# Moving the bulk loads and the main output store from the sync queue to the GpSimd DMA queue, with separate completion semaphores for the two output stores

A Trainium2 kernel in raw Bass, reviewed for correctness before it was run.

## The reference

~~~python
import numpy as np
import jax
import jax.numpy as jnp
def _softmax(x, axis=-1):
    return jax.nn.softmax(x, axis=axis)
def _gelu(x):
    return jax.nn.gelu(x, approximate=True)
def _silu(x):
    return jax.nn.silu(x)
def _sigmoid(x):
    return jax.nn.sigmoid(x)
def _layernorm(x, axis=-1, eps=1e-05):
    m = jnp.mean(x, axis=axis, keepdims=True)
    v = jnp.var(x, axis=axis, keepdims=True)
    return (x - m) / jnp.sqrt(v + eps)
def _scatter_add(tgt, idx, src, axis=0):
    return tgt.at[idx].add(src)
def _segment_sum(src, seg, n):
    return jax.ops.segment_sum(src, seg, n)
kernel_name = 'mk_adj_resnorm_d1_adj_r2_59a106'
def setup_inputs(seed: int=0):
    np.random.seed(seed)
    _w = jnp.asarray
    def _rec_inputs():
        import jax
        import jax.numpy as jnp
        _gk = jax.random.key(seed)
        x = -0.000929 + 1 * jax.random.normal(jax.random.fold_in(_gk, 1), (8192, 64), jnp.float32)
        _a = jax.random.bernoulli(jax.random.fold_in(_gk, 2), 0.000488281, (8192, 8192))
        _a = jnp.logical_or(_a, jnp.swapaxes(_a, -1, -2))
        _a = jnp.logical_or(_a, jnp.eye(8192, dtype=bool))
        _af = _a.astype(jnp.float32)
        _af = _af * jax.random.uniform(jax.random.fold_in(_gk, 3), (8192, 8192), jnp.float32, 0.05, 6.10351e-05)
        adj = _af
        return (x, adj)
    x, adj = _rec_inputs()
    def _L0_gnn_setup():
        import jax, jax.numpy as jnp
        import numpy as np
        N, D = (8192, 64)
        key = jax.random.key(seed)
        k1, k2, k3, k4 = jax.random.split(key, 4)
        X = jax.random.normal(k1, (N, D), dtype=jnp.float32)
        A_hat = jax.random.uniform(k2, (N, N), dtype=jnp.float32) / N
        w = jax.random.uniform(k3, (N,), dtype=jnp.float32)
        W_agg = jax.random.normal(k4, (D, D), dtype=jnp.float32) * (1.0 / np.sqrt(D))
        return {'X': X, 'A_hat': A_hat, 'w': w, 'W_agg': W_agg}
    _L0_gnn_all = _L0_gnn_setup()
    _L0_gnn_in = {k: v for k, v in _L0_gnn_all.items() if k in ('w', 'W_agg')}
    del _L0_gnn_all
    return {'x': x, 'adj': adj, 'L0_gnn_w': _L0_gnn_in['w'], 'L0_gnn_W_agg': _L0_gnn_in['W_agg']}
def reference(x, adj, L0_gnn_w, L0_gnn_W_agg):
    import jax
    import jax.numpy as jnp
    def _L0_gnn_ref(X, A_hat, w, W_agg):
        import jax, jax.numpy as jnp
        import numpy as np
        N, D = (8192, 64)
        agg = A_hat @ (X @ W_agg)
        aggregated_term = w[:, None] * jax.nn.relu(agg)
        residual_term = (1.0 - w)[:, None] * X
        return aggregated_term + residual_term
    x = _layernorm(x + _L0_gnn_ref(x, adj, L0_gnn_w, L0_gnn_W_agg), axis=-1)
    return x
_drawn_inputs = setup_inputs
def setup_inputs(seed=0):
    import zlib
    import numpy as np
    out = dict(_drawn_inputs(seed))
    spreads = {}
    factors = {}
    for name, (base, spread) in spreads.items():
        noise = np.random.default_rng([zlib.crc32(name.encode()), seed]).standard_normal(out[name].shape)
        drawn = base * np.exp(spread * noise) if base else spread * noise
        out[name] = jnp.asarray(drawn.astype(out[name].dtype))
    for name, factor in factors.items():
        out[name] = (out[name] * factor).astype(out[name].dtype)
    return out
~~~

## The kernel before

This version passed the check below.

~~~python
import concourse.bass as bass
from concourse import mybir
from contextlib import ExitStack
P = 128
D = 64
EPS = 1e-5
HALVES = 1
MAIN_SLOTS = 4
MID_SLOTS = 3
LAST_SLOTS = 1
SUB = 64
MAIN_LOADS = (22, 22, 20)
MID_LOADS = (16, 12, 12, 8, 8, 4, 2, 2)
LAST_LOADS = (10, 12, 12, 10, 7, 5, 4, 2, 2)
def gnn_residual_layernorm(nc, x, adj_main, adj_mid, adj_last, w, w_agg, out):
    fp32 = mybir.dt.float32
    ALU = mybir.AluOpType
    ACT = mybir.ActivationFunctionType
    AX = mybir.AxisListType
    T = x.shape[0] // P
    G = adj_main.shape[0]
    MID, LAST = G, G + 1
    MID_T0 = G * MAIN_SLOTS
    LAST_T0 = MID_T0 + MID_SLOTS
    COLS, MID_COLS = MAIN_SLOTS * P, MID_SLOTS * P
    C = len(MAIN_LOADS)
    SLOT = max(MAIN_LOADS) * COLS
    LAST_AT = T * MID_COLS
    assert SUB == T == sum(MAIN_LOADS) == sum(MID_LOADS) == sum(LAST_LOADS) and LAST_T0 + LAST_SLOTS == T
    assert LAST_AT + T * P <= C * SLOT and LAST_AT > (C - 1) * SLOT
    DVE_PRE = 2
    DVE_GROUP, VAR_STEP = 7, 6
    LAST_STEP0 = DVE_PRE + LAST * DVE_GROUP
    LAST_VAR_STEP = 4
    ctx = ExitStack()
    with ctx:
        def sb(name, shape):
            return ctx.enter_context(nc.sbuf_tensor(name, shape, fp32))
        def psum(name, shape):
            return ctx.enter_context(nc.psum_tensor(name, shape, fp32))
        def sem(name):
            return ctx.enter_context(nc.semaphore(name))
        ring = sb("ring", [P, C * SLOT])
        x_sb = sb("x_sb", [P, T, D])
        res = sb("res", [P, T, D])
        w_sb = sb("w_sb", [P, T])
        two_minus_w = sb("two_minus_w", [P, T])
        wagg2 = sb("wagg2", [P, D])
        eps = sb("eps", [P, 1])
        aggT = sb("aggT", [P, COLS])
        y = sb("y", [P, MAIN_SLOTS, D])
        sq = sb("sq", [P, MAIN_SLOTS, D])
        rowsum = sb("rowsum", [P, MAIN_SLOTS])
        varsum = sb("varsum", [P, MAIN_SLOTS])
        std = sb("std", [P, MAIN_SLOTS])
        rstd = sb("rstd", [P, MAIN_SLOTS])
        y_last = sb("y_last", [P, D])
        rstd_last = sb("rstd_last", [P, 1])
        std_last = sb("std_last", [P, 1])
        stats = sb("stats", [P, 6])
        mv = sb("mv", [P, 2])
        bank = psum("bank", [P, 8, 512])
        acc = bank[:, 0]
        mid_acc = bank[:, 1, 0:MID_COLS]
        last_acc = bank[:, 2, 0:P]
        rows_ps = bank[:, 3, 0:MAIN_SLOTS * D]
        mid_rows = bank[:, 4, 0:MID_SLOTS * D]
        last_rows = bank[:, 5, 0:D]
        loaded = [sem(f"loaded{c}") for c in range(C)]
        mid_loaded = [sem(f"mid_loaded{k}") for k in range(len(MID_LOADS))]
        last_loaded = [sem(f"last_loaded{k}") for k in range(len(LAST_LOADS))]
        slot_free = sem("slot_free")
        x_in, w_in, wagg_in = sem("x_in"), sem("w_in"), sem("wagg_in")
        eps_ready = sem("eps_ready")
        mid_done, last_done = sem("mid_done"), sem("last_done")
        agg_copied = sem("agg_copied")
        rows_done = sem("rows_done")
        dve_step = sem("dve_step")
        std_ready = sem("std_ready")
        out_ready = sem("out_ready")
        stored = sem("stored")
        out_rows = out.rearrange("(p t) d -> p t d", p=P)
        block = ctx.enter_context(nc.Block())
        @block.sync
        def _(sp):
            sp.dma_start(x_sb[:], x.rearrange("(p t) d -> p t d", p=P)).then_inc(x_in, 16)
            sp.dma_start(w_sb[:], w.rearrange("(p t) -> p t", p=P)).then_inc(w_in, 16)
            def main_load(c, load):
                j, n = sum(MAIN_LOADS[:c]), MAIN_LOADS[c]
                sp.dma_start(ring[:, c * SLOT:c * SLOT + n * COLS], load[:, :, j:j + n].rearrange("o q s n -> (o q) (s n)")
                             ).then_inc(loaded[c], 16)
            for c in range(C):
                main_load(c, adj_main[0:1, 0])
            with sp.Fori(1, G) as g:
                for c in range(C):
                    sp.wait_ge(slot_free, g * C + (c + 1 - C))
                    main_load(c, adj_main[bass.ds(g, 1), 0])
            j, freed = 0, 0
            for k, n in enumerate(MID_LOADS):
                while freed * SLOT < (j + n) * MID_COLS:
                    freed += 1
                    sp.wait_ge(slot_free, (G - 1) * C + freed)
                sp.dma_start(ring[:, j * MID_COLS:(j + n) * MID_COLS],
                             adj_mid[0, :, j:j + n].rearrange("q s n -> q (s n)")).then_inc(mid_loaded[k], 16)
                j += n
            sp.wait_ge(slot_free, G * C)
            j = 0
            for k, n in enumerate(LAST_LOADS):
                sp.dma_start(ring[:, LAST_AT + j * P:LAST_AT + (j + n) * P],
                             adj_last[:, j:j + n].rearrange("q s n -> q (s n)")).then_inc(last_loaded[k], 16)
                j += n
            sp.wait_ge(out_ready, LAST)
            sp.dma_start(out_rows[:, 0:LAST_T0], res[:, 0:LAST_T0]).then_inc(stored, 16)
        @block.gpsimd
        def _(pool):
            nc.gpsimd.memset(eps[:], EPS).then_inc(eps_ready, 1)
        @block.tensor
        def _(pe):
            pe.wait_ge(x_in, 16)
            pe.wait_ge(wagg_in, 32)
            def contract(into, at, cols, j0, n):
                for s in range(n):
                    j = j0 + s
                    last = nc.tensor.matmul(into[j % 2 * D:(j % 2 + 1) * D, 0:cols], x_sb[:, j],
                                            ring[:, at + s * cols:at + (s + 1) * cols], start=j < 2, stop=j >= T - 2)
                return last
            def turn_back(rows, n, copied):
                pe.wait_ge(agg_copied, copied)
                for i in range(n):
                    last = nc.tensor.matmul(rows[:, i * D:(i + 1) * D], aggT[:, i * P:(i + 1) * P], wagg2[:], start=True, stop=True)
                last.then_inc(rows_done, 1)
            with pe.Fori(0, G) as g:
                for c in range(C):
                    pe.wait_ge(loaded[c], g * 16 + 16)
                    contract(acc, c * SLOT, COLS, sum(MAIN_LOADS[:c]), MAIN_LOADS[c]).then_inc(slot_free, 1)
                pe.wait_ge(dve_step, g * DVE_GROUP + DVE_PRE)
                turn_back(rows_ps, MAIN_SLOTS, g + 1)
            j = 0
            for k, n in enumerate(MID_LOADS):
                pe.wait_ge(mid_loaded[k], 16)
                last = contract(mid_acc, j * MID_COLS, MID_COLS, j, n)
                j += n
            last.then_inc(mid_done, 1)
            turn_back(mid_rows, MID_SLOTS, MID + 1)
            j = 0
            for k, n in enumerate(LAST_LOADS):
                pe.wait_ge(last_loaded[k], 16)
                last = contract(last_acc, LAST_AT + j * P, P, j, n)
                j += n
            last.then_inc(last_done, 1)
            turn_back(last_rows, LAST_SLOTS, LAST + 1)
        @block.scalar
        def _(act):
            for h in range(2):
                act.dma_start(wagg2[h * D:(h + 1) * D, :], w_agg).then_inc(wagg_in, 16)
            nc.scalar.preload_act_table_set("sqrt_and_others")
            act.wait_ge(eps_ready, 1)
            def std_of(out_std, var, scale, var_step):
                act.wait_ge(dve_step, var_step)
                nc.scalar.activation(out_std, var, ACT.Sqrt, bias=eps[:, 0:1], scale=scale).then_inc(std_ready, 1)
            with act.Fori(0, G) as g:
                act.wait_ge(slot_free, g * C + C)
                nc.scalar.copy(aggT[:], acc).then_inc(agg_copied, 1)
                std_of(std[:], varsum[:], 1.0 / D, g * DVE_GROUP + (DVE_PRE + VAR_STEP))
                act.wait_ge(out_ready, g + 1)
            act.wait_ge(mid_done, 1)
            nc.scalar.copy(aggT[:, 0:MID_COLS], mid_acc).then_inc(agg_copied, 1)
            std_of(std[:, 0:MID_SLOTS], varsum[:, 0:MID_SLOTS], 1.0 / D, MID * DVE_GROUP + (DVE_PRE + VAR_STEP))
            act.wait_ge(last_done, 1)
            nc.scalar.copy(aggT[:, 0:P], last_acc).then_inc(agg_copied, 1)
            std_of(std_last[:], mv[:, 1:2], 1.0, LAST_STEP0 + LAST_VAR_STEP)
            act.wait_ge(out_ready, LAST + 1)
            act.dma_start(out_rows[:, LAST_T0:T], res[:, LAST_T0:T]).then_inc(stored, 16)
            act.wait_ge(stored, 2 * 16)
        @block.vector
        def _(dve):
            def step(instruction, count):
                instruction.then_inc(dve_step, 1)
                dve.wait_ge(dve_step, count)
            def over_row(v):
                return v.rearrange("p (n o) -> p n o", o=1).to_broadcast([P, v.shape[1], D])
            dve.wait_ge(w_in, 16)
            step(nc.vector.tensor_scalar(two_minus_w[:], w_sb[:], -1.0, 2.0, ALU.mult, ALU.add), 1)
            dve.wait_ge(x_in, 16)
            step(nc.vector.tensor_tensor(res[:], x_sb[:], over_row(two_minus_w[:]), ALU.mult), DVE_PRE)
            def normalise(g, t0, n, base):
                v, s, residual = y[:, 0:n], sq[:, 0:n], res[:, bass.ds(t0, n)]
                step(nc.vector.tensor_tensor(v, v, residual, ALU.add), base + 2)
                step(nc.vector.tensor_reduce(rowsum[:, 0:n], v, AX.X, ALU.add), base + 3)
                step(nc.vector.scalar_tensor_tensor(out=v, in0=over_row(rowsum[:, 0:n]), scalar=-1.0 / D, in1=v,
                                                    op0=ALU.mult, op1=ALU.add), base + 4)
                step(nc.vector.tensor_tensor(s, v, v, ALU.mult), base + 5)
                step(nc.vector.tensor_reduce(varsum[:, 0:n], s, AX.X, ALU.add), base + VAR_STEP)
                dve.wait_ge(std_ready, g + 1)
                step(nc.vector.reciprocal(rstd[:, 0:n], std[:, 0:n]), base + DVE_GROUP)
                nc.vector.tensor_tensor(residual, v, over_row(rstd[:, 0:n]), ALU.mult).then_inc(out_ready, 1)
            def weigh(rows, t0, n, base):
                step(nc.vector.scalar_tensor_tensor(out=y[:, 0:n], in0=rows.rearrange("p (n d) -> p n d", d=D), scalar=0.0,
                                                    in1=over_row(w_sb[:, bass.ds(t0, n)]), op0=ALU.max, op1=ALU.mult), base + 1)
            with dve.Fori(0, G) as g:
                base = g * DVE_GROUP + DVE_PRE
                dve.wait_ge(rows_done, g + 1)
                weigh(rows_ps, g * MAIN_SLOTS, MAIN_SLOTS, base)
                normalise(g, g * MAIN_SLOTS, MAIN_SLOTS, base)
            base = MID * DVE_GROUP + DVE_PRE
            dve.wait_ge(rows_done, MID + 1)
            weigh(mid_rows, MID_T0, MID_SLOTS, base)
            normalise(MID, MID_T0, MID_SLOTS, base)
            v, t = y_last[:], LAST_T0
            dve.wait_ge(rows_done, LAST + 1)
            step(nc.vector.tensor_scalar(v, last_rows, 0.0, w_sb[:, t:t + 1], ALU.max, ALU.mult), LAST_STEP0 + 1)
            step(nc.vector.tensor_tensor(v, v, res[:, t], ALU.add), LAST_STEP0 + 2)
            step(nc.vector.bn_stats(stats[:], v), LAST_STEP0 + 3)
            step(nc.vector.bn_aggr(mv[:], stats[:]), LAST_STEP0 + LAST_VAR_STEP)
            dve.wait_ge(std_ready, LAST + 1)
            step(nc.vector.reciprocal(rstd_last[:], std_last[:]), LAST_STEP0 + 5)
            nc.vector.tensor_scalar(res[:, t], v, mv[:, 0:1], rstd_last[:, 0:1], ALU.subtract, ALU.mult).then_inc(out_ready, 1)
def kernel(x, adj, L0_gnn_w, L0_gnn_W_agg):
    import numpy as np
    import concourse.bacc as bacc
    from concourse.bass_utils import run_bass_kernel_spmd
    n = x.shape[0]
    t = n // P
    c = t // SUB
    g = (t - MID_SLOTS - LAST_SLOTS) // MAIN_SLOTS
    mid_t0 = g * MAIN_SLOTS
    last_t0 = mid_t0 + MID_SLOTS
    a = np.asarray(adj).reshape(P, t, P, t)
    main = a[:, :mid_t0].reshape(P, g, MAIN_SLOTS // HALVES, HALVES, P, c, SUB).transpose(1, 5, 4, 6, 3, 2, 0)
    mid = a[:, mid_t0:last_t0].reshape(P, MID_SLOTS // HALVES, HALVES, P, c, SUB).transpose(4, 3, 5, 2, 1, 0)
    last = a[:, last_t0:].reshape(P, LAST_SLOTS // HALVES, HALVES, P, t).transpose(3, 4, 2, 1, 0)
    arrays = {
        "x_dram": np.ascontiguousarray(x),
        "adj_main_dram": np.ascontiguousarray(main).reshape(g, c, P, SUB, MAIN_SLOTS * P),
        "adj_mid_dram": np.ascontiguousarray(mid).reshape(c, P, SUB, MID_SLOTS * P),
        "adj_last_dram": np.ascontiguousarray(last).reshape(P, t, LAST_SLOTS * P),
        "w_dram": np.ascontiguousarray(L0_gnn_w),
        "w_agg_dram": np.ascontiguousarray(L0_gnn_W_agg),
    }
    nc = bacc.Bacc("TRN2", target_bir_lowering=False, num_devices=1)
    args = [nc.dram_tensor(name, v.shape, mybir.dt.from_np(v.dtype), kind="ExternalInput").ap() for name, v in arrays.items()]
    out = nc.dram_tensor("out_dram", x.shape, mybir.dt.float32, kind="ExternalOutput").ap()
    gnn_residual_layernorm(nc, *args, out)
    r = run_bass_kernel_spmd(nc, [arrays], core_ids=[0])
    return r.results[0]["out_dram"]
~~~

## The change

The kernel streams the transposed adjacency matrix through a three-slot SBUF ring, contracts it against `x`, applies `w_agg`, and finishes with a weighted residual and a layer norm. This version issues the `x`, `w` and adjacency loads and the 63-slot output store from the GpSimd queue, so that descriptors are generated in software and the sync engine has no work. Load sizes, ring layout and ring waits stay as they were. Each output store gets its own semaphore, so no semaphore collects completions from two kinds of queue.

~~~diff
--- before.py
+++ after.py
@@ -77,44 +77,42 @@
         rows_done = sem("rows_done")
         dve_step = sem("dve_step")
         std_ready = sem("std_ready")
         out_ready = sem("out_ready")
-        stored = sem("stored")
+        stored, rows_stored = sem("stored"), sem("rows_stored")
         out_rows = out.rearrange("(p t) d -> p t d", p=P)
         block = ctx.enter_context(nc.Block())
-        @block.sync
-        def _(sp):
-            sp.dma_start(x_sb[:], x.rearrange("(p t) d -> p t d", p=P)).then_inc(x_in, 16)
-            sp.dma_start(w_sb[:], w.rearrange("(p t) -> p t", p=P)).then_inc(w_in, 16)
+        @block.gpsimd
+        def _(pool):
+            nc.gpsimd.memset(eps[:], EPS).then_inc(eps_ready, 1)
+            pool.dma_start(x_sb[:], x.rearrange("(p t) d -> p t d", p=P)).then_inc(x_in, 16)
+            pool.dma_start(w_sb[:], w.rearrange("(p t) -> p t", p=P)).then_inc(w_in, 16)
             def main_load(c, load):
                 j, n = sum(MAIN_LOADS[:c]), MAIN_LOADS[c]
-                sp.dma_start(ring[:, c * SLOT:c * SLOT + n * COLS], load[:, :, j:j + n].rearrange("o q s n -> (o q) (s n)")
+                pool.dma_start(ring[:, c * SLOT:c * SLOT + n * COLS], load[:, :, j:j + n].rearrange("o q s n -> (o q) (s n)")
                              ).then_inc(loaded[c], 16)
             for c in range(C):
                 main_load(c, adj_main[0:1, 0])
-            with sp.Fori(1, G) as g:
+            with pool.Fori(1, G) as g:
                 for c in range(C):
-                    sp.wait_ge(slot_free, g * C + (c + 1 - C))
+                    pool.wait_ge(slot_free, g * C + (c + 1 - C))
                     main_load(c, adj_main[bass.ds(g, 1), 0])
             j, freed = 0, 0
             for k, n in enumerate(MID_LOADS):
                 while freed * SLOT < (j + n) * MID_COLS:
                     freed += 1
-                    sp.wait_ge(slot_free, (G - 1) * C + freed)
-                sp.dma_start(ring[:, j * MID_COLS:(j + n) * MID_COLS],
+                    pool.wait_ge(slot_free, (G - 1) * C + freed)
+                pool.dma_start(ring[:, j * MID_COLS:(j + n) * MID_COLS],
                              adj_mid[0, :, j:j + n].rearrange("q s n -> q (s n)")).then_inc(mid_loaded[k], 16)
                 j += n
-            sp.wait_ge(slot_free, G * C)
+            pool.wait_ge(slot_free, G * C)
             j = 0
             for k, n in enumerate(LAST_LOADS):
-                sp.dma_start(ring[:, LAST_AT + j * P:LAST_AT + (j + n) * P],
+                pool.dma_start(ring[:, LAST_AT + j * P:LAST_AT + (j + n) * P],
                              adj_last[:, j:j + n].rearrange("q s n -> q (s n)")).then_inc(last_loaded[k], 16)
                 j += n
-            sp.wait_ge(out_ready, LAST)
-            sp.dma_start(out_rows[:, 0:LAST_T0], res[:, 0:LAST_T0]).then_inc(stored, 16)
-        @block.gpsimd
-        def _(pool):
-            nc.gpsimd.memset(eps[:], EPS).then_inc(eps_ready, 1)
+            pool.wait_ge(out_ready, LAST)
+            pool.dma_start(out_rows[:, 0:LAST_T0], res[:, 0:LAST_T0]).then_inc(rows_stored, 16)
         @block.tensor
         def _(pe):
             pe.wait_ge(x_in, 16)
             pe.wait_ge(wagg_in, 32)
@@ -170,9 +168,10 @@
             nc.scalar.copy(aggT[:, 0:P], last_acc).then_inc(agg_copied, 1)
             std_of(std_last[:], mv[:, 1:2], 1.0, LAST_STEP0 + LAST_VAR_STEP)
             act.wait_ge(out_ready, LAST + 1)
             act.dma_start(out_rows[:, LAST_T0:T], res[:, LAST_T0:T]).then_inc(stored, 16)
-            act.wait_ge(stored, 2 * 16)
+            act.wait_ge(stored, 16)
+            act.wait_ge(rows_stored, 16)
         @block.vector
         def _(dve):
             def step(instruction, count):
                 instruction.then_inc(dve_step, 1)
~~~

## The check

The check is the build for the chip, then a run in the instruction-level simulator with its race detector on. The run must end, and the outputs must be finite and agree with the reference within bounds. The ways it can end:

A. it passes
B. a data race: two accesses to the same memory (SBUF, PSUM or DRAM) that nothing orders, a PSUM bank conflict among them
C. a semaphore race: a wait that different increments can meet, or an increment or clear that is not ordered with a wait and can change what the wait sees
D. deadlock or hang: instructions wait on each other for ever, whether the build finds the cycle, the simulator stops, or the run times out
E. NaN or inf turns up in an output or on the way
F. wrong values: finite, but they differ from the reference by more than the check allows
G. a read of memory that was never written or still holds another tile's data, or an access out of bounds
H. the build refuses the kernel: no space, an operand or instruction that the hardware rules do not allow, or a check of the builder such as low-precision accumulation
I. the chip stops the program with an error

## The review, before the run

The arithmetic on PE, ACT and DVE is untouched. The risk lies in the new issuing engine, the ring waits it now carries, and the final store accounting.

**Ring, main groups.** With T = 64, G is 15 and C is 3.
- `main_load` writes slot c. PE reads it after `pe.wait_ge(loaded[c], g * 16 + 16)` and then increments `slot_free`.
- The reload waits on `pool.wait_ge(slot_free, g * C + (c + 1 - C))`. At g=1, c=0 that is 1, and at g=14, c=2 it is 42. Each is exactly the increment made after the previous use of that slot.
- Only one DMA is in flight per `loaded[c]`, so partial completions of two transfers cannot mix. The final value is 240, which matches PE's last wait.

**Ring, mid and last.** SLOT is 11264.
- Mid ends at columns 6144, 10752, 15360, 18432, 21504, 23040, 23808 and 24576. `freed` is therefore 1, 1, 2, 2, 2, 3, 3, 3, so the waits are 43, 44 and 45.
- Last starts at 24576, where mid ends, and stops at 32768 of 33792. It follows `pool.wait_ge(slot_free, G * C)`, which is 45. Every mid and last load has its own semaphore.

**Deadlock.** Pool first runs the `eps` memset, which waits on nothing, and then the loads. Its `slot_free` waits need PE progress on loads already issued. `out_ready >= LAST` (16) is met by 15 main groups plus mid. None of these needs the final store. SP has no block function and no written wait needs it.

**Stores.**
- Pool stores `res[:, 0:63]` after `out_ready` reaches 16. DVE then touches only `res[:, 63]`, which is disjoint.
- ACT stores slot 63 after 17.
- ACT then waits `stored` for 16 and `rows_stored` for 16. Each semaphore has one 16-count producer, so neither wait can be met by the other DMA.

**GpSimd DMA rules.**
- No load casts or transposes, and nothing touches PSUM.
- The largest partition row is 22·512·4 = 45056 bytes, contiguous on both sides, and all tiles have 128 partitions.
- One descriptor per row gives about nine per engine per DMA. The mid and last loads add up to 17 transfers, about 153 per engine, if all were outstanding. That is small against a 16 KiB per partition carveout of 16-byte descriptors. If space ran short, earlier transfers would drain without needing Pool.
- The Trainium skill's SBUF page says DVE two-port modes can starve software descriptor generation. That costs time and changes no order.

**SBUF space.** The ring takes 132 KiB, `x_sb` and `res` 32 KiB, and the rest under 6 KiB. The total of about 169 KiB is below the usable 208 KiB.

**Other engines under new timing.**
- `acc`: PE overwrites it only after `agg_copied >= g+1`.
- `rows_ps`: PE waits `dve_step >= 7g+2`, the count after the previous group's reciprocal, which follows DVE's PSUM read.
- `aggT`: ACT's next main or mid copy follows `out_ready`. The last copy follows `last_done`, which PE posts after the mid turn-back.
- `y`: the next `weigh` follows `rows_done`, which depends on that ACT copy and hence on the final read of `y`.
- None of these orders depends on which queue loaded the data.

**Initial data.** PE waits for `x_in` 16 and `wagg_in` 32, DVE waits for `w_in` and `x_in`, and ACT waits for `eps_ready`. Every producer still makes exactly those increments.

**Numerics.** Same layouts, same order of contraction, same epilogue. Variance is non-negative and `eps` is added before the square root.

The place that deserves the least trust is the register-addressed load `main_load(c, adj_main[bass.ds(g, 1), 0])` inside `pool.Fori(1, G)`. Its acceptance depends on how the builder treats the GpSimd queue. It is still a plain same-dtype copy with only a dynamic DRAM offset.

Chances: A 89%, B 2%, C 1%, D 2%, E 0.5%, F 1%, G 0.5%, H 3%, I 1%.

Forecast: A

## The result

The version passed the check. It also gave the right result on a Trainium2 chip.

## An earlier try

An earlier version of this change failed with a semaphore race:

~~~text
SemaphoreRace: Activation (I-394) increments semaphore 132:stored from 16 to 32 and is not ordered after Pool (I-500)'s wait for it >= 16, which can be met by Pool (I-111) (incremented it to 16) and also by this update: on hardware the wait may pass after either.
~~~

From that version to this one:

~~~diff
--- before.py
+++ after.py
@@ -78,7 +78,7 @@
         dve_step = sem("dve_step")
         std_ready = sem("std_ready")
         out_ready = sem("out_ready")
-        stored = sem("stored")
+        stored, rows_stored = sem("stored"), sem("rows_stored")
         out_rows = out.rearrange("(p t) d -> p t d", p=P)
         block = ctx.enter_context(nc.Block())
         @block.gpsimd
@@ -111,7 +111,7 @@
                              adj_last[:, j:j + n].rearrange("q s n -> q (s n)")).then_inc(last_loaded[k], 16)
                 j += n
             pool.wait_ge(out_ready, LAST)
-            pool.dma_start(out_rows[:, 0:LAST_T0], res[:, 0:LAST_T0]).then_inc(stored, 16)
+            pool.dma_start(out_rows[:, 0:LAST_T0], res[:, 0:LAST_T0]).then_inc(rows_stored, 16)
         @block.tensor
         def _(pe):
             pe.wait_ge(x_in, 16)
@@ -169,7 +169,8 @@
             std_of(std_last[:], mv[:, 1:2], 1.0, LAST_STEP0 + LAST_VAR_STEP)
             act.wait_ge(out_ready, LAST + 1)
             act.dma_start(out_rows[:, LAST_T0:T], res[:, LAST_T0:T]).then_inc(stored, 16)
-            act.wait_ge(stored, 2 * 16)
+            act.wait_ge(stored, 16)
+            act.wait_ge(rows_stored, 16)
         @block.vector
         def _(dve):
             def step(instruction, count):
~~~

## Which parts matter

Each of these was run through the same check:

- the change without its part at lines 174 to 174 (from `act.wait_ge(stored, 2 * 16)`) of the kernel before: deadlocked ("DeadlockException: Deadlock detected! / simulate(): machine quiescent with 5 timeline(s) still parked — deadlock: /   core 0 I-490: parked on SemWait { wait: SyncWait { sync_type: semaphore, id: 132, ant_name: Some("stored"), wait_mode: sem_ge_imm, wait_value: Some(32), wait_reg: None }, receive_overhead_ns: 4 }")

## Why

The riskiest part is the accounting of the two output stores, and the earlier try decides it. There, Pool's store `pool.dma_start(out_rows[:, 0:LAST_T0], res[:, 0:LAST_T0])` and ACT's store of slot 63 both incremented `stored`.

By the source alone that looks sound. The only written wait was `act.wait_ge(stored, 2 * 16)`, and 32 needs both full increments. Yet the tool reported "Pool (I-500)'s wait for it >= 16", which Pool's own store could meet "and also by this update", meaning ACT's increment from 16 to 32.

No written wait of the kernel makes Pool wait on `stored`. The wait was therefore most likely added at build time, to drain Pool's own DMAs before Pool ends. That origin is inferred from the message and the code; no run isolates it. The kernel before shared `stored` between SP and ACT in the same way and passed, so the move to Pool is what exposed the sharing.

The present version gives each output store its own semaphore. Pool's store ends in `.then_inc(rows_stored, 16)` and ACT's in `.then_inc(stored, 16)`. Any wait for 16 on either one now has a single DMA that can meet it.

The waiting side had to change too. In code order, ACT issues its store, which brings `stored` to 16, and then waits. With the producers split but `act.wait_ge(stored, 2 * 16)` kept, nothing could supply the other 16, because Pool's store increments `rows_stored`. The run with that part left out shows this: I-490 is parked on `stored` with `wait_value: Some(32)`. The passing pair is `act.wait_ge(stored, 16)` and `act.wait_ge(rows_stored, 16)`.

The other semaphores that Pool's DMAs increment already had one issuing queue each. `x_in`, `w_in`, `loaded[c]`, `mid_loaded[k]` and `last_loaded[k]` come from Pool only, and `wagg_in` from ACT only.

The ring keeps its order. `pool.wait_ge(slot_free, g * C + (c + 1 - C))` asks for 1 at g=1, c=0 and for 42 at g=14, c=2, each being PE's increment for the previous use of that slot. A threshold one lower would let a reload overwrite columns PE still reads (not run). Mid loads wait for 43, 44 and 45, and last loads follow `pool.wait_ge(slot_free, G * C)`, which is 45.

Pool's store is safe against DVE. `out_ready` reaches 16 after 15 main groups and mid, and the one part of `res` that DVE writes afterwards is `res[:, t]` with t = 63, outside `res[:, 0:LAST_T0]`.

Pool cannot block itself before the first loads. The `eps` memset waits on nothing, and every later wait needs only work fed by DMAs that Pool has already issued and by ACT's two `w_agg` loads, which wait on nothing.

The evidence leaves three things open. Dropping only `act.wait_ge(rows_stored, 16)` was not run, so it is unknown whether Pool's apparent final wait would cover that store. Restoring SP as the issuer with split semaphores was not run. The deadlock message reports five parked timelines but prints only one, so where the others stood is not shown.

## On a chip

The result already reports the right output on a Trainium2 chip, so correctness there rests on that report. Speed is not shown: the Trainium skill's SBUF page says VectorE work in a two-port mode can hold up descriptor generation for DMAs issued from GpSimd, which could delay the ring loads without changing their order.

## The review in hindsight

The forecast was right. The deciding step was under Stores: "Each semaphore has one 16-count producer, so neither wait can be met by the other DMA." That is the property the earlier try lacked. The ring counts and the deadlock argument also stand.

There is one omission, and it did not affect the forecast. The review gave least trust to the register-addressed load in `pool.Fori(1, G)`, while the store semaphores were the place that had failed in the earlier try, before the split. On those semaphores it considered only the two waits ACT states and did not ask whether the move to Pool brings a wait that the source does not show.

The diff pointed that way: a change of issuing engine needs no second store semaphore by the source's own waits, since a wait for 32 on a shared `stored` already demands both stores. The review recorded the split as safe without asking why it was needed. Of the material printed here, only the tool message shows that wait, and it does so for the earlier try.

## What to carry to other kernels

When DMAs move to another issuing engine, list every semaphore and the queues that increment it. In the earlier try, a semaphore shared by a GpSimd DMA and an ACT DMA raced on a Pool wait that the kernel text does not contain, and one semaphore per output store passed. When a shared semaphore is split, split every wait on the old sum as well: the kept wait for 32 on a semaphore that now ends at 16 deadlocked.
